# A change to a kernel

A Trainium2 kernel in Tile for eight cores. Each change is traced through the code before it is run; then its result is given, and at the end why.

## The inputs

From the reference program:

~~~python
kernel_name = 'mk_adaln_d1_jaxref_r4_297c4b'
~~~

The reference program's inputs, by name, type and shape, before any split over the cores:

~~~text
L0_attn_hidden_states: bfloat16 [2, 2048, 256]
L0_attn_ln_gamma: bfloat16 [256]
L0_attn_ln_beta: bfloat16 [256]
L0_attn_W_qkv: bfloat16 [768, 256]
L0_attn_b_qkv: bfloat16 [768]
L0_attn_W_out: bfloat16 [256, 256]
L0_attn_b_out: bfloat16 [256]
L0_ffn_gate_w: bfloat16 [8, 256]
L0_ffn_gate_b: bfloat16 [8]
L0_ffn_w1: bfloat16 [8, 256, 256]
L0_ffn_b1: bfloat16 [8, 256]
L0_ffn_w2: bfloat16 [8, 256, 256]
L0_ffn_b2: bfloat16 [8, 256]
L0_ffn_w3: bfloat16 [8, 256, 256]
L0_ffn_b3: bfloat16 [8, 256]
L0_c: bfloat16 [2, 256]
L0_wmod: bfloat16 [256, 1536]
~~~

## The kernel

This version passes the check below.

~~~python
import numpy as np
import concourse.bass as bass
import concourse.tile as tile
from concourse import mybir
from concourse.libnrt import (
    PhysicalAddress,
    get_dma_mask_from_physical,
    logical_to_physical_core_id,
)
from concourse.masks import make_identity
F32 = mybir.dt.float32
BF = mybir.dt.bfloat16
U32 = mybir.dt.uint32
ALU = mybir.AluOpType
ACTF = mybir.ActivationFunctionType
ET = mybir.EngineType
EPS = 1e-5
VW = 17
SLOT = 1024 + 4 * 16 * VW
BLOCKS = [(t, 0, 128) for t in range(4)]
def input_shard_spec():
    return {
        "L0_attn_hidden_states": ("core_a", ("core_b", "hbm"), None),
        "L0_c": ("core_a", None),
    }
def _phys(arm, r):
    chip = arm.logical - arm.logical % 8
    return logical_to_physical_core_id(chip + r, arm.node_id_4, trn_type="TRN2")
def _engines(mask, n, taken=0):
    mine = [e for e in range(16) if (mask & ~taken) >> e & 1][:n]
    assert len(mine) == n
    return sum(1 << e for e in mine)
def kernel(tc, ins, outs):
    nc = tc.nc
    V, S, P, T = nc.vector, nc.scalar, nc.gpsimd, nc.tensor
    g = lambda n: ins["L0_" + n]
    x_d, c_d, wmod_d = g("attn_hidden_states"), g("c"), g("wmod")
    out_d = outs[0]
    nb = len(BLOCKS)
    with (
        tc.sbuf_pool(name="sb", bufs=1) as sb,
        tc.sbuf_pool(name="wk", bufs=2) as wk,
        tc.psum_pool(name="ps", bufs=1) as ps,
    ):
        rot = [6, 7]
        def bank(k, shape, dt=F32, name="bk"):
            return ps.tile(shape, dt, offset=2048 * k, name=name)
        def otile(shape, dt=F32):
            rot.append(rot.pop(0))
            return bank(rot[-1], shape, dt, "o")
        res = sb.tile([128, 4, 256], BF, name="res")
        gbuf = sb.tile([128, 4, 8, 256], BF, name="gbuf")
        cc = sb.tile([128, 2], BF, name="cc")
        nc.scalar.dma_start(out=cc[:], in_=c_d[0].rearrange("(c p) -> p c", p=128))
        xt = sb.tile([128, 4, 256], BF, name="xt")
        nc.sync.dma_start(out=xt[:], in_=x_d[0].rearrange("(t p) f -> p t f", p=128))
        wm = sb.tile([128, 2, 512], BF, name="wm")
        wm2 = sb.tile([128, 2, 1024], BF, name="wm2")
        wmv = wmod_d[:, :].rearrange("(c p) n -> p c n", p=128)
        nc.sync.dma_start(out=wm[:], in_=wmv[:, :, 0:512])
        wqkv = sb.tile([128, 6, 256], BF, name="wqkv")
        nc.scalar.dma_start(out=wqkv[:], in_=g("attn_W_qkv")[:, :].rearrange("(n p) f -> p n f", p=128))
        pcol = sb.tile([128, 10], BF, name="pcol")
        nc.sync.dma_start(out=pcol[:, 0:2], in_=g("attn_ln_gamma")[:].rearrange("(c p) -> p c", p=128))
        nc.sync.dma_start(out=pcol[:, 2:4], in_=g("attn_ln_beta")[:].rearrange("(c p) -> p c", p=128))
        nc.sync.dma_start(out=pcol[:, 4:10], in_=g("attn_b_qkv")[:].rearrange("(c p) -> p c", p=128))
        tab = np.zeros((128, 10), np.float32)
        par = (np.arange(128) // 16) % 2
        tab[:, 0] = 0.25 * (par == 0)
        tab[:, 1] = 0.25 * (par == 1)
        tab[:, 2:10] = np.arange(8)
        tab_d = nc.inline_tensor(tab)
        ct = sb.tile([128, 10], F32, name="ct")
        nc.sync.dma_start(ct[:], tab_d[:])
        nc.sync.dma_start(out=wm2[:], in_=wmv[:, :, 512:1536])
        wo = sb.tile([128, 2, 256], BF, name="wo")
        nc.sync.dma_start(out=wo[:], in_=g("attn_W_out")[:, :].rearrange("(n p) f -> p n f", p=128))
        rows = sb.tile([24, 256], BF, name="rows")
        nc.sync.dma_start(out=rows[0:8, :], in_=g("ffn_gate_w")[:, :])
        nc.sync.dma_start(out=rows[8:16, :], in_=g("ffn_b1")[:, :])
        nc.sync.dma_start(out=rows[16:24, :], in_=g("ffn_b2")[:, :])
        bo = sb.tile([128, 256], BF, name="bo")
        nc.sync.dma_start(out=bo[:], in_=g("attn_b_out")[:].partition_broadcast(128))
        gateb = sb.tile([128, 8], BF, name="gateb")
        nc.sync.dma_start(out=gateb[:], in_=g("ffn_gate_b")[:].partition_broadcast(128))
        b3 = sb.tile([8, 256], BF, name="b3")
        nc.sync.dma_start(out=b3[:], in_=g("ffn_b3")[:, :])
        w1 = sb.tile([128, 8, 2, 256], BF, name="w1")
        w2 = sb.tile([128, 8, 2, 256], BF, name="w2")
        w3 = sb.tile([128, 8, 2, 256], BF, name="w3")
        order = tc.manual_schedule(engines={ET.PE, ET.Activation, ET.DVE, ET.Pool})
        order.__enter__()
        warm = sb.tile([128, 1], F32, name="warm")
        V.memset(warm[:], 0.0)
        S.activation(warm[:], warm[:], ACTF.Exp)
        nhalf = sb.tile([128, 4], F32, name="nhalf")
        V.memset(nhalf[:], -0.5)
        idb = sb.tile([128, 128], BF, name="idb")
        make_identity(nc, idb[:])
        kv0 = sb.tile([128, SLOT], BF, name="kv0")
        kvr = [sb.tile([128, SLOT], BF, name=f"kvr{d}") for d in range(3)]
        def vslot(t):
            return t[:, 1024:SLOT].rearrange("p (t h e) -> p t h e", t=4, h=16)
        P.memset(vslot(kv0)[:, :, :, 16:17], 1.0)
        idf = sb.tile([128, 128], F32, name="idf")
        make_identity(nc, idf[:])
        def rstd(dst, var, sl=slice(0, 128)):
            n = dst.shape[1]
            P.tensor_scalar(dst, var, EPS, None, op0=ALU.add)
            P.tensor_tensor(dst, dst, nhalf[sl, 0:n], op=ALU.pow)
        mv = sb.tile([128, 4, 2], F32, name="mv")
        rs = sb.tile([128, 4], F32, name="rs")
        def ln_stats(dst_mv, src):
            st = wk.tile([128, 6], F32, name="st", bufs=4)
            V.bn_stats(out=st[:], in_=src)
            V.bn_aggr(out=dst_mv, in_=st[:])
        for t in range(2):
            ln_stats(mv[:, t, :], xt[:, t, :])
        rstd(rs[:, 0:2], mv[:, 0:2, 1])
        ex = wk.tile([128, 2], F32, name="ex")
        S.activation(ex[:], cc[:], ACTF.Exp, scale=-1.0)
        V.tensor_scalar(ex[:], ex[:], 1.0, None, op0=ALU.add)
        V.reciprocal(ex[:], ex[:])
        sf = sb.tile([128, 2], F32, name="sf")
        V.tensor_tensor(sf[:], ex[:], cc[:], op=ALU.mult)
        sbc = sb.tile([128, 2, 2, 128], BF, name="sbc")
        V.tensor_copy(sbc[:, 0], sf[:].unsqueeze(2).to_broadcast([128, 2, 128]))
        shi = sbc[:, 0, :, 0]
        for t in range(2, 4):
            ln_stats(mv[:, t, :], xt[:, t, :])
        rstd(rs[:, 2:4], mv[:, 2:4, 1])
        colsa = sb.tile([128, 10], F32, name="colsa")
        V.tensor_copy(colsa[:], pcol[:])
        sa = sb.tile([128, 256], F32, name="sa")
        c1 = sb.tile([128, 256], F32, name="c1")
        pms = [bank(6, [128, 256], name="pm"), bank(7, [128, 256], name="pm")]
        for half in (1, 0):
            for k in range(2):
                T.matmul(pms[half][:], lhsT=sbc[:, 0, k, :], rhs=wm[:, k, half * 256 : half * 256 + 256], start=k == 0, stop=k == 1)
        ns = {}
        for t in (2, 3):
            nm1 = wk.tile([128, 1], F32, name="nm1", bufs=2)
            ns[t] = wk.tile([128, 256], F32, name="n1", bufs=2)
            P.tensor_scalar(nm1[:], mv[:, t, 0:1], rs[:, t : t + 1], -1.0, op0=ALU.mult, op1=ALU.mult)
            S.activation(ns[t][:], xt[:, t, :], ACTF.Identity, bias=nm1[:], scale=rs[:, t : t + 1])
        V.tensor_scalar(c1[:], pms[1][:], 1.0, None, op0=ALU.add)
        S.copy(sa[:], pms[0][:])
        wT = sb.tile([128, 2, 768], BF, name="wT")
        wTr = sb.tile([128, 2, 512], BF, name="wTr")
        pw = [bank(c, [128, 768], BF, "pw") for c in range(2)]
        for c in range(2):
            for n in range(6):
                T.transpose(pw[c][:, n * 128 : n * 128 + 128], wqkv[:, n, c * 128 : c * 128 + 128], idb[:])
        for c in range(2):
            S.activation(wT[:, c, :], pw[c][:], ACTF.Copy, scale=colsa[:, c : c + 1])
        h = sb.tile([128, 4, 256], F32, name="h")
        ys = sb.tile([128, 4, 256], BF, name="ys")
        xnT = sb.tile([128, 2, 4, 128], BF, name="xnT")
        qp = sb.tile([128, 2, 4, 2, 128], BF, name="qp")
        bqc = sb.tile([128, 2], F32, name="bqc")
        mv2s, rs2s, nm2s = {}, {}, {}
        def stats(t):
            if t >= 2:
                P.tensor_tensor(ns[t][:], ns[t][:], c1[:], op=ALU.mult)
                yield
                P.tensor_tensor(h[:, t, :], ns[t][:], sa[:], op=ALU.add)
            else:
                tmp = wk.tile([128, 256], F32, name="tmp")
                V.scalar_tensor_tensor(tmp[:], xt[:, t, :], mv[:, t, 0:1], c1[:], op0=ALU.subtract, op1=ALU.mult)
                V.scalar_tensor_tensor(h[:, t, :], tmp[:], rs[:, t : t + 1], sa[:], op0=ALU.mult, op1=ALU.add)
            yield
        def stats2(t):
            mv2s[t] = mv2 = wk.tile([128, 2], F32, name="mv2", bufs=4)
            rs2s[t] = rs2 = wk.tile([128, 1], F32, name="rs2", bufs=4)
            nm2s[t] = nm2 = wk.tile([128, 1], F32, name="nm2", bufs=4)
            ln_stats(mv2[:], h[:, t, :])
            rstd(rs2[:], mv2[:, 1:2])
            if t < 3:
                P.tensor_scalar(nm2[:], mv2[:, 0:1], rs2[:], -1.0, op0=ALU.mult, op1=ALU.mult)
        def norm2(t):
            if t < 3:
                S.activation(ys[:, t, :], h[:, t, :], ACTF.Identity, bias=nm2s[t][:], scale=rs2s[t][:])
            else:
                V.tensor_scalar(ys[:, t, :], h[:, t, :], mv2s[t][:, 0:1], rs2s[t][:], op0=ALU.subtract, op1=ALU.mult)
        def turn(t):
            pt = bank(2 if t == 0 else 7, [128, 256], BF, "pt")[:]
            for c in range(2):
                T.transpose(pt[:, c * 128 : c * 128 + 128], ys[:, t, c * 128 : c * 128 + 128], idb[:])
            V.tensor_copy(xnT[:, :, t, :], pt.rearrange("p (c q) -> p c q", c=2))
        def q_mm(t, pq):
            for n in range(2):
                for c in range(2):
                    T.matmul(pq[:, n * 128 : n * 128 + 128], lhsT=wT[:, c, n * 128 : n * 128 + 128],
                             rhs=xnT[:, c, t, :], start=c == 0, stop=c == 1)
        def q_evac(t, pq):
            for n in range(2):
                V.scalar_tensor_tensor(
                    qp[:, n, t], pq[:, n * 128 : n * 128 + 128].unsqueeze(1).to_broadcast([128, 2, 128]),
                    bqc[:, n : n + 1], ct[:, 0:2].unsqueeze(2).to_broadcast([128, 2, 128]),
                    op0=ALU.add, op1=ALU.mult)
        pkvs = {}
        def proj(t):
            if t == 0:
                pkvs["q"] = pq = bank(4, [128, 256], name="pq")
                q_mm(0, pq[:])
            pkvs[t] = pk, pv = bank((3, 0, 6, 6)[t], [128, 256], name="pk"), bank((5, 1, 5, 5)[t], [128, 256], name="pv")
            for n in range(2):
                for c in range(2):
                    T.matmul(pk[:, n * 128 : n * 128 + 128], lhsT=wT[:, c, 256 + n * 128 : 384 + n * 128],
                             rhs=xnT[:, c, t, :], start=c == 0, stop=c == 1)
            for c in range(2):
                T.matmul(pv[:], lhsT=xnT[:, c, t, :], rhs=wT[:, c, 512:768], start=c == 0, stop=c == 1)
        def k_evac(t):
            (S.copy if t == 0 else V.tensor_copy)(kv0[:, 0:1024].rearrange("p (n q) -> p n q", n=2)[:, :, t * 128 : t * 128 + 128],
                          pkvs[t][0][:].rearrange("p (n q) -> p n q", n=2))
        def v_evac(t):
            (S.copy if t < 2 else V.tensor_copy)(
                vslot(kv0)[:, t, :, 0:16], pkvs[t][1][:].rearrange("p (h d) -> p h d", h=16))
        cctx = tc.collective(replica_groups=[list(range(8))], shared_outs=[k[:] for k in kvr] + [gbuf[:]], sems=3 + nb)
        cx = cctx.__enter__()
        def send():
            for arm in tc.SwitchCoreId([ET.Pool]):
                me = arm.logical % 8
                taken = 0
                for d in range(1, 4):
                    ph = _phys(arm, me ^ d)
                    m = _engines(get_dma_mask_from_physical(arm.pa.phys, ph), 5, taken)
                    taken |= m
                    pa = PhysicalAddress.from_phys(ph)
                    cx.remote_dma_fused([bass.RemoteDMATransfer(
                        dma_engine_mask=m, srcs=[kv0[:]],
                        dsts=[bass.Dst(kvr[d - 1][:], rid=pa.rid, pnc=pa.pnc, write_sem=cx.sems[d - 1].sem)])])
            for d in range(3):
                cx.wait_inc(cx.sems[d], 5, acquire=[kvr[d][:]])
        def slot(kt):
            return kv0[:] if kt < 4 else kvr[kt // 4 - 1][:]
        def kslot(n, kt):
            j = kt % 4
            return slot(kt)[:, n * 512 + j * 128 : n * 512 + j * 128 + 128]
        cols = sb.tile([128, 2, 24], F32, name="cols")
        ga = sb.tile([128, 256], F32, name="ga")
        gb = sb.tile([128, 256], F32, name="gb")
        modc = sb.tile([128, 4], F32, name="modc")
        woT = sb.tile([128, 2, 256], BF, name="woT")
        boe = sb.tile([128, 256], F32, name="boe")
        base = sb.tile([128, 4, 256], F32, name="base")
        def setup():
            for w, nm in ((w1, "ffn_w1"), (w2, "ffn_w2"), (w3, "ffn_w3")):
                P.tensor_copy(w[0:1, 0, 0, 0:1], kvr[2][0:1, 0:1])
                nc.sync.dma_start(out=w[:], in_=g(nm)[:, :, :].rearrange("e (c p) o -> p e c o", p=128))
            V.tensor_tensor(sbc[:, 1], sf[:].unsqueeze(2).to_broadcast([128, 2, 128]), sbc[:, 0], op=ALU.subtract)
            for t in range(1, 4):
                pq = otile([128, 256])
                q_mm(t, pq[:])
                q_evac(t, pq[:])
                yield 0
            pm2 = otile([128, 2, 256])
            for i, off in enumerate((0, 768)):
                for k in range(4):
                    T.matmul(pm2[:, i], lhsT=sbc[:, k // 2, k % 2, :], rhs=wm2[:, k % 2, off : off + 256], start=k == 0, stop=k == 3)
            src = wk.tile([128, 2, 256], F32, name="gsrc")
            V.tensor_copy(src[:], pm2[:])
            sg = wk.tile([128, 2, 256], F32, name="sg")
            V.tensor_scalar(sg[:], src[:], 0.0, 2.0, op0=ALU.is_ge, op1=ALU.mult)
            V.tensor_scalar(sg[:], sg[:], -1.0, None, op0=ALU.add)
            V.scalar_tensor_tensor(src[:], src[:], -1.0, src[:], op0=ALU.mult, op1=ALU.max)
            for i, dst in enumerate((ga, gb)):
                V.scalar_tensor_tensor(dst[:], src[:, i], 0.25, sg[:, i], op0=ALU.max, op1=ALU.mult)
            yield 0
            pv = otile([128, 2, 256], BF)
            for c in range(2):
                for n in range(2):
                    T.transpose(pv[:, c, n * 128 : n * 128 + 128], wqkv[:, 4 + n, c * 128 : c * 128 + 128], idb[:])
            V.tensor_copy(wTr[:, :, 256:512], pv[:])
            yield 0
            woN = sb.tile([128, 2, 256], BF, name="woN")
            pw = otile([128, 2, 256], BF)
            for c in range(2):
                for n in range(2):
                    T.transpose(pw[:, c, n * 128 : n * 128 + 128], wo[:, n, c * 128 : c * 128 + 128], idb[:])
            V.tensor_copy(woN[:], pw[:])
            yield 0
            pbv = otile([128, 2])
            for n in range(2):
                for c in range(2):
                    T.matmul(pbv[:, n : n + 1], lhsT=wTr[:, c, 256 + n * 128 : 384 + n * 128], rhs=pcol[:, 2 + c : 3 + c],
                             start=c == 0, stop=c == 1)
            bvc = sb.tile([128, 2], F32, name="bvc")
            V.tensor_tensor(bvc[:], pbv[:], colsa[:, 8:10], op=ALU.add)
            bvb = sb.tile([128, 2, 128], BF, name="bvb")
            V.tensor_copy(bvb[:], bvc[:].unsqueeze(2).to_broadcast([128, 2, 128]))
            yield 1
            pb = otile([128, 256])
            for c in range(2):
                T.matmul(pb[:], lhsT=bvb[:, c, :], rhs=woN[:, c, :], start=c == 0, stop=c == 1)
            V.tensor_tensor(boe[:], pb[:], bo[:], op=ALU.add)
            for t in range(4):
                P.tensor_tensor(base[:, t, :], h[:, t, :], boe[:], op=ALU.add)
                P.tensor_tensor(base[:, t, :], base[:, t, :], ga[:], op=ALU.mult)
                P.tensor_tensor(base[:, t, :], base[:, t, :], xt[:, t, :], op=ALU.add)
            yield 0
            pw = otile([128, 2, 256], BF)
            for c in range(2):
                for n in range(2):
                    src = wo[:, n, :].rearrange("o (t r e) -> o r t e", t=2, r=4)[:, 2 * c : 2 * c + 2]
                    tmp = wk.tile([128, 2, 2, 32], BF, name="wtmp", bufs=4)
                    V.tensor_copy(tmp[:], src)
                    T.transpose(pw[:, c, n * 128 : n * 128 + 128], tmp[:].rearrange("p a b c -> p (a b c)"), idb[:])
            V.tensor_copy(woT[:], pw[:])
            yield 0
            pt = otile([128, 2, 24], BF)
            for c in range(2):
                T.transpose(pt[:, c, :], rows[:, c * 128 : c * 128 + 128], idb[0:24, 0:24])
            V.tensor_copy(cols[:], pt[:])
            yield 0
            pc = otile([128, 4])
            for j in range(4):
                off = 256 + 128 * j
                for k in range(2):
                    T.matmul(pc[:, j : j + 1], lhsT=wm2[:, k, off : off + 128], rhs=shi[:, k : k + 1], start=k == 0, stop=k == 1)
            V.tensor_copy(modc[:, 0:2], pc[:, 0:2])
            V.tensor_scalar(modc[:, 2:4], pc[:, 2:4], 1.0, None, op0=ALU.add)
        sent = []
        def flush_out(b):
            blk, p0, nq = BLOCKS[b]
            inc = sent[b]
            cx.wait_inc(cx.sems[3 + b], inc, acquire=[gbuf[p0 : p0 + nq, blk]])
            od = out_d[:, :, :].rearrange("a (r b p) f -> b p (a r) f", r=4, p=128)
            nc.sync.dma_start(out=od[blk][p0 : p0 + nq], in_=gbuf[p0 : p0 + nq, blk])
        def post(b, last):
            blk, p0, nq = BLOCKS[b]
            sl = slice(p0, p0 + nq)
            cT = wk.tile([128, 4, 128], BF, name="cT")
            V.tensor_copy(cT[:, :, 0:nq], ctx[:, 0 : 4 * nq].rearrange("p (r q) -> p r q", r=4))
            yield 1
            tp = otile([128, 16, 32], BF)
            for r in range(4):
                T.transpose(tp[sl, 4 * r : 4 * r + 4, :].rearrange("p a b -> p (a b)"), cT[:, r, 0:nq], idb[:])
            rden = wk.tile([128, 16], F32, name="rden")
            V.reciprocal(rden[sl], tp[sl, :, 16])
            cn = wk.tile([128, 16, 16], BF, name="cn")
            V.tensor_tensor(cn[sl], tp[sl, :, 0:16], rden[sl].unsqueeze(2).to_broadcast([nq, 16, 16]), op=ALU.mult)
            yield 1
            tp2 = otile([128, 2, 128], BF)
            cnf = cn[sl].rearrange("p a b -> p (a b)")
            for c in range(2):
                T.transpose(tp2[:, c, 0:nq], cnf[:, c * 128 : c * 128 + 128], idb[sl, sl])
            cnT = wk.tile([128, 2, 128], BF, name="cnT")
            V.tensor_copy(cnT[:, :, 0:nq], tp2[:, :, 0:nq])
            yield 1
            ao = otile([128, 256])
            for c in range(2):
                T.matmul(ao[sl], lhsT=cnT[:, c, 0:nq], rhs=woT[:, c, :], start=c == 0, stop=c == 1)
            x1 = wk.tile([128, 256], F32, name="x1")
            V.tensor_tensor(x1[sl], ao[sl], ga[sl], op=ALU.mult)
            V.tensor_tensor(x1[sl], x1[sl], base[sl, blk, :], op=ALU.add)
            mv = wk.tile([128, 2], F32, name="mvp")
            st = wk.tile([128, 6], F32, name="stp")
            V.bn_stats(out=st[sl], in_=x1[sl])
            V.bn_aggr(out=mv[sl], in_=st[sl])
            rs = wk.tile([128, 1], F32, name="rsp")
            rstd(rs[sl], mv[sl, 1:2], sl)
            z = wk.tile([128, 256], F32, name="z")
            V.tensor_scalar(z[sl], x1[sl], mv[sl, 0:1], rs[sl], op0=ALU.subtract, op1=ALU.mult)
            yield 1
            yield 1
            zt = otile([128, 2, 128])
            for c in range(2):
                T.transpose(zt[:, c, 0:nq], z[sl, c * 128 : c * 128 + 128], idf[sl, sl])
            h2f = wk.tile([128, 2, 128], F32, name="h2f")
            h2 = wk.tile([128, 2, 128], BF, name="h2")
            for c in range(2):
                V.tensor_scalar(h2f[:, c, 0:nq], zt[:, c, 0:nq], modc[:, 2 + c : 3 + c], modc[:, c : c + 1],
                                op0=ALU.mult, op1=ALU.add)
            V.tensor_copy(h2[:, :, 0:nq], h2f[:, :, 0:nq])
            yield 1
            acc = wk.tile([128, 256], F32, name="acc")
            cw = wk.tile([128, 8], F32, name="cw")
            cwT = wk.tile([8, 128], BF, name="cwT")
            ep = 256 // nq
            def layer(p, w, src, bcol):
                po = otile([128, ep, 2, nq])
                for j in range(ep):
                    for o in range(2):
                        for c in range(2):
                            T.matmul(po[:, j, o, :], lhsT=w[:, p * ep + j, c, o * 128 : o * 128 + 128],
                                     rhs=src(j)[:, c, 0:nq], start=c == 0, stop=c == 1)
                dst = wk.tile([128, ep, 2, nq], BF, name="hid", bufs=6)
                for j in range(ep):
                    for o in range(2):
                        bias = cols[:, o, bcol + p * ep + j : bcol + p * ep + j + 1]
                        if last and o:
                            S.activation(dst[:, j, o, :], po[:, j, o, :], ACTF.Relu, bias=bias)
                        else:
                            V.tensor_scalar(dst[:, j, o, :], po[:, j, o, :], bias, 0.0, op0=ALU.add, op1=ALU.max)
                return dst
            def layer3(e, srcs):
                po = otile([128, 2, 256])
                for j in range(2):
                    for c in range(2):
                        T.matmul(po[sl, j], lhsT=srcs[j][:, c, :], rhs=w3[:, e + j, c, :], start=c == 0, stop=c == 1)
                for j in range(2):
                    V.scalar_tensor_tensor(acc[sl], po[sl, j], cw[sl, e + j : e + j + 1], acc[sl], op0=ALU.mult, op1=ALU.add)
            def gate():
                lgp = otile([128, 8])
                for c in range(2):
                    T.matmul(lgp[sl], lhsT=h2f[:, c, 0:nq], rhs=cols[:, c, 0:8], start=c == 0, stop=c == 1)
                lg = wk.tile([128, 8], F32, name="lg")
                V.tensor_tensor(lg[sl], lgp[sl], gateb[sl], op=ALU.add)
                mx = wk.tile([128, 8], F32, name="mx")
                V.max(out=mx[sl], in_=lg[sl])
                ix = wk.tile([128, 8], U32, name="ix")
                V.max_index(out=ix[sl], in_max=mx[sl], in_values=lg[sl])
                ixf = wk.tile([128, 2], F32, name="ixf")
                V.tensor_copy(ixf[sl], ix[sl, 0:2])
                nm = wk.tile([128, 1], F32, name="nm")
                V.tensor_scalar(nm[sl], mx[sl, 0:1], -1.0, None, op0=ALU.mult)
                pe = wk.tile([128, 8], F32, name="pe")
                den = wk.tile([128, 1], F32, name="den")
                S.activation(pe[sl], lg[sl], ACTF.Exp, bias=nm[sl], accum_out=den[sl])
                return pe, den, ixf
            def gate2(pe, den, ixf):
                V.reciprocal(den[sl], den[sl])
                V.tensor_scalar(pe[sl, 0:2], pe[sl, 0:2], den[sl], None, op0=ALU.mult)
                m2 = wk.tile([128, 8], F32, name="m2")
                V.tensor_scalar(cw[sl], ct[sl, 2:10], ixf[sl, 0:1], pe[sl, 0:1], op0=ALU.is_equal, op1=ALU.mult)
                V.tensor_scalar(m2[sl], ct[sl, 2:10], ixf[sl, 1:2], pe[sl, 1:2], op0=ALU.is_equal, op1=ALU.mult)
                cwb = wk.tile([128, 8], BF, name="cwb")
                V.tensor_tensor(cw[sl], cw[sl], m2[sl], op=ALU.add)
                V.tensor_copy(cwb[sl], cw[sl])
                return cwb
            h1, hh2 = {}, {}
            np_ = 8 // ep
            gt = gate()
            yield 0
            for p in range(np_ + 2):
                if p < np_:
                    h1[p] = layer(p, w1, lambda j: h2[:], 8)
                    yield 0
                if p == 0:
                    cwb = gate2(*gt)
                if 1 <= p < np_ + 1:
                    hh2[p - 1] = layer(p - 1, w2, lambda j: h1[p - 1][:, j], 16)
                    yield 0
                if p == 1:
                    cwp = otile([8, 128], BF)
                    T.transpose(cwp[:, 0:nq], cwb[sl], idb[sl, sl])
                    V.tensor_copy(cwT[:, 0:nq], cwp[:, 0:nq])
                    yield 0
                if p == 2:
                    pz = otile([128, 256])
                    T.matmul(pz[sl], lhsT=cwT[:, 0:nq], rhs=b3[:], start=True, stop=True)
                    V.tensor_copy(acc[sl], pz[sl])
                    yield 0
                if 2 <= p:
                    for k in range(0, ep, 2):
                        layer3((p - 2) * ep + k, [hh2[p - 2][:, k], hh2[p - 2][:, k + 1]])
                        yield 0
            V.tensor_tensor(acc[sl], acc[sl], gb[sl], op=ALU.mult)
            V.tensor_tensor(res[sl, blk, :], acc[sl], x1[sl], op=ALU.add)
            sent.append(cx.remote_dma_broadcast_einops(
                gbuf[sl, blk], res[sl, blk, :], remote_sem=cx.sems[3 + b], repeat="R p f -> S p R f"))
            if b:
                flush_out(b - 1)
            if last:
                flush_out(b)
        jobs = []
        for b, (t, p0, nq) in enumerate(BLOCKS):
            w = 128 // nq
            jobs += [(b, kt, tuple(range(r, r + w))) for kt in range(16) for r in range(0, 4, w)]
        units = []
        for b in range(nb):
            mine = [j for j in jobs if j[0] == b]
            while mine:
                n = 2 if len(units) % 2 or len(mine) == 4 else 3
                units.append(mine[:n])
                mine = mine[n:]
        side = [setup()]
        def qk(u, js):
            sp = bank(3 * (u % 2), [128, 1024 if u % 2 else 1536], name="sp")
            cur = [[] for _ in js]
            for jj, (b, kt, rr) in enumerate(js):
                t, p0, nq = BLOCKS[b]
                for k, r in enumerate(rr):
                    for n in range(2):
                        o = jj * 512 + k * 4 * nq + n * 2 * nq
                        cur[jj].append((sp[:, o : o + 2 * nq].rearrange("p (a q) -> p a q", a=2),
                                        kslot(n, kt)[32 * r : 32 * r + 32, :],
                                        qp[32 * r : 32 * r + 32, n, t, :, p0 : p0 + nq]))
            for m in range(max(len(c) for c in cur)):
                for c in cur:
                    if m < len(c):
                        T.matmul(c[m][0], lhsT=c[m][1], rhs=c[m][2], start=True, stop=True)
            return sp
        def pvm(js, pt):
            for jj, (b, kt, rr) in enumerate(js):
                t, p0, nq = BLOCKS[b]
                for k, r in enumerate(rr):
                    for ii in range(4):
                        hd = 8 * (ii // 2) + 2 * r + ii % 2
                        o = jj * 512 + k * 4 * nq + ii * nq
                        T.matmul(ctx[32 * ii : 32 * ii + VW, r * nq : r * nq + nq],
                                 lhsT=vslot(slot(kt))[:, kt % 4, hd, :], rhs=pt[:, o : o + nq],
                                 start=kt == 0 and r == 0, stop=kt == 15, skip_group_check=True)
                if kt == 15 and rr[-1] == 3:
                    gen = post(b, b == nb - 1)
                    side.append(gen)
                    next(gen)
                    return True
        def step(budget):
            while side and budget > 0:
                try:
                    budget -= 1
                    if next(side[0]):
                        return
                except StopIteration:
                    side.pop(0)
        pend = []
        def unit(u):
            js = units[u]
            sp = qk(u, js)
            pt = wk.tile([128, 1536], BF, name="pt", bufs=6)
            n = 512 * len(js)
            S.activation(pt[:, 0:n], sp[:, 0:n], ACTF.Exp)
            if u % 2 == 0 and u > 4:
                while len(pend) > 1:
                    if pvm(*pend.pop(0)):
                        break
            if u > 4:
                step(1)
            pend.append((js, pt))
        st = [stats(t) for t in range(4)]
        next(st[0])
        next(st[2])
        stats2(0)
        next(st[1])
        next(st[2])
        stats2(1)
        next(st[3])
        norm2(0)
        for c in range(2):
            S.copy(wTr[:, c, 0:256], pw[c][:, 0:256])
        turn(0)
        pb0 = bank(7, [128, 2], name="pb0")
        for n in range(2):
            for c in range(2):
                T.matmul(pb0[:, n : n + 1], lhsT=wTr[:, c, n * 128 : n * 128 + 128], rhs=pcol[:, 2 + c : 3 + c],
                         start=c == 0, stop=c == 1)
        proj(0)
        norm2(1)
        stats2(2)
        next(st[3])
        V.tensor_tensor(bqc[:], pb0[:], colsa[:, 4:6], op=ALU.add)
        q_evac(0, pkvs["q"][:])
        k_evac(0)
        turn(1)
        proj(1)
        v_evac(0)
        stats2(3)
        norm2(2)
        k_evac(1)
        v_evac(1)
        unit(0)
        turn(2)
        proj(2)
        k_evac(2)
        v_evac(2)
        norm2(3)
        unit(1)
        turn(3)
        proj(3)
        k_evac(3)
        v_evac(3)
        send()
        ctx = bank(5, [128, 512], name="ctx")
        V.memset(ctx[:], 0.0)
        for u in range(2, len(units)):
            unit(u)
        for p in pend:
            pvm(*p)
        rot[:] = [6, 7, 0, 1, 2, 3, 4]
        while side:
            step(100)
        order.__exit__(None, None, None)
        cctx.__exit__(None, None, None)
~~~

## The check

Each version is built for the chip and then run in the instruction-level simulator with its race detector on. The run must end, and the outputs must be finite and agree with the reference within bounds. A version can fail by a data race, a semaphore race, a deadlock, NaN or inf, wrong values, a read of memory that it has not written, or a refusal by the build. The simulator fills memory that was never written with NaN and refuses most reads of bytes that still belong to an earlier tile. Tile gives a tile its slot at its first write; tiles of one tag take their slots in the order in which the code first writes them, while other ready work may be reordered; a deadlock over slots is found when the kernel is built.

## Change 1, to the kernel above

~~~diff
--- before.py
+++ after.py
@@ -17,7 +17,7 @@
 EPS = 1e-5
 VW = 17
 SLOT = 1024 + 4 * 16 * VW
-BLOCKS = [(t, 0, 128) for t in range(4)]
+BLOCKS = [(0, 0, 128), (1, 0, 128), (2, 0, 128), (3, 0, 64), (3, 64, 64)]
 def input_shard_spec():
     return {
         "L0_attn_hidden_states": ("core_a", ("core_b", "hbm"), None),
@@ -240,13 +240,14 @@
         cols = sb.tile([128, 2, 24], F32, name="cols")
         ga = sb.tile([128, 256], F32, name="ga")
         gb = sb.tile([128, 256], F32, name="gb")
+        gbb = sb.tile([128, 256], BF, name="gbb")
         modc = sb.tile([128, 4], F32, name="modc")
         woT = sb.tile([128, 2, 256], BF, name="woT")
         boe = sb.tile([128, 256], F32, name="boe")
         base = sb.tile([128, 4, 256], F32, name="base")
         def setup():
             for w, nm in ((w1, "ffn_w1"), (w2, "ffn_w2"), (w3, "ffn_w3")):
-                P.tensor_copy(w[0:1, 0, 0, 0:1], kvr[2][0:1, 0:1])
+                P.tensor_copy(w[0:1, 0, 0, 0:1], kvr[0][0:1, 0:1])
                 nc.sync.dma_start(out=w[:], in_=g(nm)[:, :, :].rearrange("e (c p) o -> p e c o", p=128))
             V.tensor_tensor(sbc[:, 1], sf[:].unsqueeze(2).to_broadcast([128, 2, 128]), sbc[:, 0], op=ALU.subtract)
             for t in range(1, 4):
@@ -306,7 +307,7 @@
                     tmp = wk.tile([128, 2, 2, 32], BF, name="wtmp", bufs=4)
                     V.tensor_copy(tmp[:], src)
                     T.transpose(pw[:, c, n * 128 : n * 128 + 128], tmp[:].rearrange("p a b c -> p (a b c)"), idb[:])
-            V.tensor_copy(woT[:], pw[:])
+            V.tensor_tensor(woT[:], pw[:], ga[:].unsqueeze(1).to_broadcast([128, 2, 256]), op=ALU.mult)
             yield 0
             pt = otile([128, 2, 24], BF)
             for c in range(2):
@@ -320,6 +321,12 @@
                     T.matmul(pc[:, j : j + 1], lhsT=wm2[:, k, off : off + 128], rhs=shi[:, k : k + 1], start=k == 0, stop=k == 1)
             V.tensor_copy(modc[:, 0:2], pc[:, 0:2])
             V.tensor_scalar(modc[:, 2:4], pc[:, 2:4], 1.0, None, op0=ALU.add)
+            V.tensor_copy(gbb[:], gb[:])
+            V.tensor_tensor(b3[:], b3[:], gbb[0:8], op=ALU.mult)
+            yield 1
+            for e in range(8):
+                V.tensor_tensor(w3[:, e], w3[:, e], gbb[:].unsqueeze(1).to_broadcast([128, 2, 256]), op=ALU.mult)
+                yield 1
         sent = []
         def flush_out(b):
             blk, p0, nq = BLOCKS[b]
@@ -327,11 +334,13 @@
             cx.wait_inc(cx.sems[3 + b], inc, acquire=[gbuf[p0 : p0 + nq, blk]])
             od = out_d[:, :, :].rearrange("a (r b p) f -> b p (a r) f", r=4, p=128)
             nc.sync.dma_start(out=od[blk][p0 : p0 + nq], in_=gbuf[p0 : p0 + nq, blk])
-        def post(b, last):
+        tail = []
+        def post(b):
             blk, p0, nq = BLOCKS[b]
             sl = slice(p0, p0 + nq)
             cT = wk.tile([128, 4, 128], BF, name="cT")
-            V.tensor_copy(cT[:, :, 0:nq], ctx[:, 0 : 4 * nq].rearrange("p (r q) -> p r q", r=4))
+            src = ctx[:, 0 : 4 * nq].rearrange("p (r q) -> p r q", r=4)
+            V.tensor_copy(cT[:, :, 0:nq], src)
             yield 1
             tp = otile([128, 16, 32], BF)
             for r in range(4):
@@ -341,6 +350,7 @@
             cn = wk.tile([128, 16, 16], BF, name="cn")
             V.tensor_tensor(cn[sl], tp[sl, :, 0:16], rden[sl].unsqueeze(2).to_broadcast([nq, 16, 16]), op=ALU.mult)
             yield 1
+            yield 1
             tp2 = otile([128, 2, 128], BF)
             cnf = cn[sl].rearrange("p a b -> p (a b)")
             for c in range(2):
@@ -351,26 +361,26 @@
             ao = otile([128, 256])
             for c in range(2):
                 T.matmul(ao[sl], lhsT=cnT[:, c, 0:nq], rhs=woT[:, c, :], start=c == 0, stop=c == 1)
-            x1 = wk.tile([128, 256], F32, name="x1")
-            V.tensor_tensor(x1[sl], ao[sl], ga[sl], op=ALU.mult)
-            V.tensor_tensor(x1[sl], x1[sl], base[sl, blk, :], op=ALU.add)
+            x1 = wk.tile([128, 256], F32, name="x1", bufs=3)
+            V.tensor_tensor(x1[sl], ao[sl], base[sl, blk, :], op=ALU.add)
             mv = wk.tile([128, 2], F32, name="mvp")
             st = wk.tile([128, 6], F32, name="stp")
             V.bn_stats(out=st[sl], in_=x1[sl])
             V.bn_aggr(out=mv[sl], in_=st[sl])
             rs = wk.tile([128, 1], F32, name="rsp")
-            rstd(rs[sl], mv[sl, 1:2], sl)
+            V.tensor_scalar(rs[sl], mv[sl, 1:2], EPS, None, op0=ALU.add)
+            P.tensor_tensor(rs[sl], rs[sl], nhalf[sl, 0:1], op=ALU.pow)
+            yield 1
+            yield 1
             z = wk.tile([128, 256], F32, name="z")
             V.tensor_scalar(z[sl], x1[sl], mv[sl, 0:1], rs[sl], op0=ALU.subtract, op1=ALU.mult)
             yield 1
-            yield 1
-            zt = otile([128, 2, 128])
-            for c in range(2):
-                T.transpose(zt[:, c, 0:nq], z[sl, c * 128 : c * 128 + 128], idf[sl, sl])
             h2f = wk.tile([128, 2, 128], F32, name="h2f")
             h2 = wk.tile([128, 2, 128], BF, name="h2")
             for c in range(2):
-                V.tensor_scalar(h2f[:, c, 0:nq], zt[:, c, 0:nq], modc[:, 2 + c : 3 + c], modc[:, c : c + 1],
+                zt = otile([128, 128])
+                T.transpose(zt[:, 0:nq], z[sl, c * 128 : c * 128 + 128], idf[sl, sl])
+                V.tensor_scalar(h2f[:, c, 0:nq], zt[:, 0:nq], modc[:, 2 + c : 3 + c], modc[:, c : c + 1],
                                 op0=ALU.mult, op1=ALU.add)
             V.tensor_copy(h2[:, :, 0:nq], h2f[:, :, 0:nq])
             yield 1
@@ -378,6 +388,7 @@
             cw = wk.tile([128, 8], F32, name="cw")
             cwT = wk.tile([8, 128], BF, name="cwT")
             ep = 256 // nq
+            count = [0]
             def layer(p, w, src, bcol):
                 po = otile([128, ep, 2, nq])
                 for j in range(ep):
@@ -386,10 +397,11 @@
                             T.matmul(po[:, j, o, :], lhsT=w[:, p * ep + j, c, o * 128 : o * 128 + 128],
                                      rhs=src(j)[:, c, 0:nq], start=c == 0, stop=c == 1)
                 dst = wk.tile([128, ep, 2, nq], BF, name="hid", bufs=6)
+                count[0] += 1
                 for j in range(ep):
                     for o in range(2):
                         bias = cols[:, o, bcol + p * ep + j : bcol + p * ep + j + 1]
-                        if last and o:
+                        if tail and count[0] % 2:
                             S.activation(dst[:, j, o, :], po[:, j, o, :], ACTF.Relu, bias=bias)
                         else:
                             V.tensor_scalar(dst[:, j, o, :], po[:, j, o, :], bias, 0.0, op0=ALU.add, op1=ALU.max)
@@ -400,7 +412,8 @@
                     for c in range(2):
                         T.matmul(po[sl, j], lhsT=srcs[j][:, c, :], rhs=w3[:, e + j, c, :], start=c == 0, stop=c == 1)
                 for j in range(2):
-                    V.scalar_tensor_tensor(acc[sl], po[sl, j], cw[sl, e + j : e + j + 1], acc[sl], op0=ALU.mult, op1=ALU.add)
+                    dst = res[sl, blk, :] if e + j == 7 else acc[sl]
+                    V.scalar_tensor_tensor(dst, po[sl, j], cw[sl, e + j : e + j + 1], acc[sl], op0=ALU.mult, op1=ALU.add)
             def gate():
                 lgp = otile([128, 8])
                 for c in range(2):
@@ -429,40 +442,39 @@
                 V.tensor_tensor(cw[sl], cw[sl], m2[sl], op=ALU.add)
                 V.tensor_copy(cwb[sl], cw[sl])
                 return cwb
+            def bias3(cwb):
+                cwp = otile([8, 128], BF)
+                T.transpose(cwp[:, 0:nq], cwb[sl], idb[sl, sl])
+                V.tensor_copy(cwT[:, 0:nq], cwp[:, 0:nq])
             h1, hh2 = {}, {}
             np_ = 8 // ep
+            h1[0] = layer(0, w1, lambda j: h2[:], 8)
             gt = gate()
-            yield 0
-            for p in range(np_ + 2):
+            yield 1
+            for p in range(1, np_ + 2):
                 if p < np_:
                     h1[p] = layer(p, w1, lambda j: h2[:], 8)
-                    yield 0
-                if p == 0:
+                    yield 1
+                if p == 1:
                     cwb = gate2(*gt)
-                if 1 <= p < np_ + 1:
+                if p < np_ + 1:
                     hh2[p - 1] = layer(p - 1, w2, lambda j: h1[p - 1][:, j], 16)
-                    yield 0
-                if p == 1:
-                    cwp = otile([8, 128], BF)
-                    T.transpose(cwp[:, 0:nq], cwb[sl], idb[sl, sl])
-                    V.tensor_copy(cwT[:, 0:nq], cwp[:, 0:nq])
-                    yield 0
+                    if p == 2:
+                        bias3(cwb)
+                    yield 1
                 if p == 2:
                     pz = otile([128, 256])
                     T.matmul(pz[sl], lhsT=cwT[:, 0:nq], rhs=b3[:], start=True, stop=True)
-                    V.tensor_copy(acc[sl], pz[sl])
-                    yield 0
+                    V.tensor_tensor(acc[sl], pz[sl], x1[sl], op=ALU.add)
                 if 2 <= p:
                     for k in range(0, ep, 2):
                         layer3((p - 2) * ep + k, [hh2[p - 2][:, k], hh2[p - 2][:, k + 1]])
-                        yield 0
-            V.tensor_tensor(acc[sl], acc[sl], gb[sl], op=ALU.mult)
-            V.tensor_tensor(res[sl, blk, :], acc[sl], x1[sl], op=ALU.add)
+                        yield 1
             sent.append(cx.remote_dma_broadcast_einops(
                 gbuf[sl, blk], res[sl, blk, :], remote_sem=cx.sems[3 + b], repeat="R p f -> S p R f"))
             if b:
                 flush_out(b - 1)
-            if last:
+            if b == nb - 1:
                 flush_out(b)
         jobs = []
         for b, (t, p0, nq) in enumerate(BLOCKS):
@@ -472,7 +484,7 @@
         for b in range(nb):
             mine = [j for j in jobs if j[0] == b]
             while mine:
-                n = 2 if len(units) % 2 or len(mine) == 4 else 3
+                n = 2 if len(units) % 2 or len(mine) in (2, 4) else 3
                 units.append(mine[:n])
                 mine = mine[n:]
         side = [setup()]
@@ -503,7 +515,7 @@
                                  lhsT=vslot(slot(kt))[:, kt % 4, hd, :], rhs=pt[:, o : o + nq],
                                  start=kt == 0 and r == 0, stop=kt == 15, skip_group_check=True)
                 if kt == 15 and rr[-1] == 3:
-                    gen = post(b, b == nb - 1)
+                    gen = post(b)
                     side.append(gen)
                     next(gen)
                     return True
@@ -579,7 +591,10 @@
         for p in pend:
             pvm(*p)
         rot[:] = [6, 7, 0, 1, 2, 3, 4]
+        tail.append(True)
         while side:
-            step(100)
+            for gen in list(side):
+                if next(gen, None) is None:
+                    side.remove(gen)
         order.__exit__(None, None, None)
         cctx.__exit__(None, None, None)
~~~

### Trace

1. Hunks in order.
 - `BLOCKS`: five entries, the last two (3,0,64) and (3,64,64). This reaches `nb`, `sems=3+nb`, jobs, units, `ctx` columns and partition slices.
 - `gbb`: a new [128,256] BF tile. The gate read for the weight DMAs moves from `kvr[2]` to `kvr[0]`.
 - `woT` is multiplied by `ga`; `b3` and `w3` are multiplied in place by `gbb`; nine more yields.
 - `post`: `last` is replaced by `tail`; two extra yields before the gate; no `ga` multiply on `ao`; `x1` gets bufs=3; eps moves to Vector; yields move; `zt` is split in two.
 - `layer` alternates engines by `count`; `layer3` writes `res` for expert 7; `bias3` becomes a function; the loop starts at p=1; `acc` starts from `pz` plus `x1`.
 - Unit split: `len(mine) in (2, 4)`. The tail becomes a round robin.

2. Units by hand. A 64-job block starting at even u takes 3,2 twelve times (60 jobs), then 4 remain at even: 2, then 2. That is 26 units, so blocks 0 to 2 use u=0 to 77. Block 3 has w=2, so 16×2=32 jobs; from u=78 it takes 3,2 six times (30), then 2 at even: 13 units, u=78 to 90. Block 4 starts at u=91 (odd): 2,3 six times, then 2 at odd: 13 units, u=91 to 103. Odd units never exceed 1024 columns, banks 3 and 4; even units stay within banks 0 to 2.

3. `qk` at nq=64: `o = jj*512 + k*4*nq + n*2*nq` gives 0,128,256,384, filling one bank exactly. `pvm` reads `pt[:, o:o+64]` at k*256+ii*64, with ii=2n+a, which matches the layout. Indices close.

4. Does the new job shape mix row tiles in one bank? In the old shape a job held one r, so each bank saw one row tile. Now bank jj receives r=0,0,1,1 (or 2,2,3,3), with lhsT at `32 * r : 32 * r + 32`. Per m the order is bank 0, bank 1, bank 2, so between the last r=0 write and the first r=1 write to bank 0 stand one or two matmuls on other banks. The Trainium skill's PSUM page warns that different row tiles may not write one bank at the same time, that software must separate them, and that a collision is an error on silicon. No wait stands between these writes; TensorE has queue order. The TensorE page states that matmuls start and end in program order, yet tiles run about 4 ns apart, so overlap is possible on the chip. Whether the simulator's detector models two same-engine row tiles cannot be read from the printed lines. This stays open as the main risk, of kind B.

5. `ctx` at nq=64: columns r*64 up to 256. `start=kt == 0 and r == 0` is met once per quadrant ii, by the first matmul issued there in the block; r=1 to 3 at kt=0 find clear bits and overwrite. Rows 17 to 31 of each quadrant keep the memset zeros. `post(3)` copies `ctx` inside `pvm` before any block 4 matmul into `ctx` is issued, and that copy names `ctx`, so Tile orders the overwrite. Closed by `next(gen)`.

6. Does setup finish before `post(0)` uses `woT`, `w3`, `b3`, `modc`? Setup yields: 3 (q), then 7 up to `cols`, then 1 after `b3`, then 8 for `w3`: 19, plus the stop. Steps run from u=5, one per unit, so the stop is met at u=24. `post(0)` is created at u=28, when unit 25 is popped, and it stands behind setup in `side` anyway. `qp` for t=1 is written at u=5, well before u=26.

7. Does the algebra hold? `woT` columns are output features, and `ga` varies along the same axis and is equal on all partitions, so `ao` arrives scaled; `base` already holds (h+boe)*ga+xt. `w3[:, e]` is [128,2,256] with the last axis output, and `gbb` broadcasts over c. `b3` uses `gbb[0:8]`, partition start 0 on both inputs. Then `acc` = pz + x1 plus experts 0 to 6, and expert 7 lands in `res`. The old `gb` multiply and x1 add are covered. The added cost is one bf16 rounding on weights, of the same size as the rounding of `cnT` and of the hidden tiles.

8. Gate read `kvr[0][0:1, 0:1]`: its bytes arrive by remote DMA, and `cx.wait_inc(cx.sems[d], 5, acquire=[kvr[d][:]])` for d=0 precedes in `send()`. The w DMAs overwrite the marked element after the copy, and the `w3` multiply names `w3`, so it waits on the DMA. Vector stalling there holds up nothing that the DMA needs, since Pool and the remote sends are already past.

9. `post` loop. nq=128: ep=2, np_=4; p=1 makes h1[1], hh2[0]; p=2 makes h1[2], hh2[1], bias, layer3(0); p=5 runs layer3(6). nq=64: ep=4, np_=2; p=1 makes h1[1], hh2[0]; p=2 makes hh2[1], bias, layer3(0), layer3(2); p=3 runs layer3(4), layer3(6). `cwb` exists at p=1 and `cwT` is written in `bias3` before `pz`. Every expert is used once.

10. Operands at partitions 64 to 127. `rs`, `nhalf`, `mv`, `x1`, `base`, `acc`, `cw`, `ct` all take `sl`, so two-input Vector instructions start in one quadrant. Transposes pair `cnf`, `z` and `cwb` with `idb[sl, sl]` or `idf[sl, sl]`, same row start. `ao[sl]`, `lgp[sl]`, `pz[sl]`, `tp[sl]` start at output partition 64, a legal column tile start under the skill's TensorE page. `pow` on Pool touches SBUF only. No two-PSUM-input instruction was added: the `woT` multiply, `ao` add and `pz` add each have one.

11. Could the tail lock up on slots? `post(2)` starts at u=80 and stops on its 21st next, at u=99. `post(3)`, created at u=92, takes nexts 2 to 5 at u=100 to 103. `post(4)` takes its first in the final `pvm`. The round robin therefore keeps `post(3)` four nexts ahead.
 - `hid`, 6 slots: `post(3)` writes at nexts 9 to 12; `post(4)`'s first is issued after `post(3)`'s next 13, when only hh2[0] and hh2[1] live. At most about four are held.
 - Two-slot tags serve two generators; `x1` has three slots.
 - `pt`, 6 slots: after a break at u=80, pend is [78,79], growing to four before u=82, plus one new: five.

12. PSUM slots. Each `otile` is filled and evacuated before the bank's next one is issued; in next 8 `zt` is read before its successor, and in next 9 `po` is evacuated before `lgp`. In the tail bank 5 is left out of `rot`, so `ctx` is untouched. `layer` gives a whole `po` to one engine, so Scalar and Vector do not share that bank.

13. `sent` order: `post(3)` stops four rounds before `post(4)`, so `sent[3]` precedes `sent[4]`. Block 4 calls `flush_out(3)`, then `flush_out(4)` through `b == nb - 1`. Semaphores 3 to 7 are one per block, and the `gbuf` halves are disjoint by partition. In the round robin, `next(gen, None) is None` is true only at the stop, because the generators yield 0 or 1.

14. Weighing. The counts, slots, order and algebra all close. The riskiest new access is the pair of row tiles written into one `sp` bank (step 4), for which only TensorE's program order stands, and which the printed lines do not settle for the simulator. Next, far behind, come refusals of fp32 matmuls at partition 64. The forecast is a pass, with a PSUM bank conflict the likeliest alternative.

Verdict before the run: it passes the check (chance of passing: 73 in 100).

### Result

The version failed with a data race.

~~~text
concourse.bass_interp.WorkerRaceCondition: Worker process crashed during simulation: 1 (exit code 1), 2 (exit code 1), 3 (exit code 1), 4 (exit code 1), 5 (exit code 1), 6 (exit code 1), 7 (exit code 1), 8 (exit code 1)
Worker 1 raised bass_rust.PsumBankConflict: PSUM bank conflict (core 0): PE WRITE(sp_3813) and the earlier PE WRITE(sp_3813) both use PSUM bank 0, partitions 0-31, and nothing orders them: the earlier instruction is PE instruction #2840 and engine PE is only synchronized with PE instructions through #2784. PSUM collision: two Tensor Engine matmuls from different row tiles (stationary operands at SBUF partitions 0 and 32, tiling mode 32x128) write the same PSUM bank quadrant (partitions 0-127 and 0-127) without ordering. The PE array runs different row tiles of one tiling mode concurrently; on  [cut]
Prior Instruction I-3817 :  PE Matmult out=[dt.float32@sp_3813_set+128:[[1536, 128], [1, 128]]] in=[dt.bfloat16@qp_226_set+1792:[[2048, 32], [128, 2], [1, 64]], dt.bfloat16@kv0_149_set+512:[[2112, 32], [1, 128]]] start_tensor_calc=True stop_tensor_calc=True tile_size=(32, 128) tile_position=(0, 0) ldweights=False  layer=timed_kernel
Current Instruction I-3820 :  PE Matmult out=[dt.float32@sp_3813_set+256:[[1536, 128], [1, 128]]] in=[dt.bfloat16@qp_226_set+66304:[[2048, 32], [128, 2], [1, 64]], dt.bfloat16@kv0_149_set+67584:[[2112, 32], [1, 128]]] start_tensor_calc=True stop_tensor_calc=True tile_size=(32, 128) tile_position=(32, 0) ldweights=False  layer=timed_kernel
Prior Instruction Traceback:
File "kernel.py", line 590, in kernel
unit(u)
File "kernel.py", line 533, in unit
sp = qk(u, js)
File "kernel.py", line 505, in qk
T.matmul(c[m][0], lhsT=c[m][1], rhs=c[m][2], start=True, stop=True)
~~~

## Trying a fix

Step 4 of the trace found this. The message names PE writes I-3817 and I-3820 into `sp_3813`, bank 0, partitions 0-31: columns 128 and 256, tile positions (0, 0) and (32, 0). PE is synchronized only through #2784, short of #2840. `tuple(range(r, r + w))` supplied both rows; one bank must receive one `r`, with two `kt` filling it.

~~~diff
--- before.py
+++ after.py
@@ -480,5 +480,5 @@
         for b, (t, p0, nq) in enumerate(BLOCKS):
             w = 128 // nq
-            jobs += [(b, kt, tuple(range(r, r + w))) for kt in range(16) for r in range(0, 4, w)]
+            jobs += [(b, tuple(range(kt, kt + w)), r) for kt in range(0, 16, w) for r in range(4)]
         units = []
         for b in range(nb):
@@ -492,7 +492,7 @@
             sp = bank(3 * (u % 2), [128, 1024 if u % 2 else 1536], name="sp")
             cur = [[] for _ in js]
-            for jj, (b, kt, rr) in enumerate(js):
+            for jj, (b, kk, r) in enumerate(js):
                 t, p0, nq = BLOCKS[b]
-                for k, r in enumerate(rr):
+                for k, kt in enumerate(kk):
                     for n in range(2):
                         o = jj * 512 + k * 4 * nq + n * 2 * nq
@@ -506,7 +506,7 @@
             return sp
         def pvm(js, pt):
-            for jj, (b, kt, rr) in enumerate(js):
+            for jj, (b, kk, r) in enumerate(js):
                 t, p0, nq = BLOCKS[b]
-                for k, r in enumerate(rr):
+                for k, kt in enumerate(kk):
                     for ii in range(4):
                         hd = 8 * (ii // 2) + 2 * r + ii % 2
@@ -515,5 +515,5 @@
                                  lhsT=vslot(slot(kt))[:, kt % 4, hd, :], rhs=pt[:, o : o + nq],
                                  start=kt == 0 and r == 0, stop=kt == 15, skip_group_check=True)
-                if kt == 15 and rr[-1] == 3:
+                if kt == 15 and r == 3:
                     gen = post(b)
                     side.append(gen)
~~~

Each `sp` bank now sees one row tile, and the half blocks keep 32 jobs and 13 units. In `ctx`, `kt` 0 with `r` 0 still comes first in every quadrant, and the last job is `kt` 14 and 15 with `r` 3, so `post` starts after the whole sum. Other half-block tiles use one row tile per bank. A hidden fault in the 64-partition broadcasts, or the added rounding of weights near a routing tie, remains possible; a pass is likelier. Chance of passing: 80 in 100.

The patched version passed the check.

The run confirms that with one `r` per job the bank conflict is gone and that values, slots and the 64-partition broadcasts pass. The patched version was not run on a chip. The patch cures the fault by regrouping the half-block jobs and adds no wait. It keeps five blocks, both halves and every other part of the change; the printed code shows no other place to mend.

## Why change 1 failed

The deciding rule is in the Trainium skill's PSUM page, and the message repeats it: matmuls from different row tiles may not write one bank quadrant at the same time, and software must order them. TensorE's queue order does not. Before the change each job held one `r`, so each bank of an `sp` tile had one row tile.

The skill page measured error 1004 for such pairs at four or more fp32 columns; these write 128. Whether this pair would overlap on a chip, with two matmuls between, this run does not show.

The trace in hindsight. Step 4 found the exact pair and the right rule, then left it open: "Whether the simulator's detector models two same-engine row tiles cannot be read from the printed lines." Step 14 turned that into a pass. The stated check covers data races, and the skill page gives the hazard as a hardware error needing software order. Step 4 itself noted that only queue order stood between the writes, so the finding was complete and should have set the forecast to a failure by a data race.

Step 11 holds: when the round robin begins `post(3)` has taken 5 nexts and `post(4)` 1, a lead of four. The list visits `post(3)` first, so `post(4)`'s next 9, its first `hid` write, follows `post(3)`'s next 13.

Step 7 undercounts its cost, without effect on the result: `V.tensor_copy(gbb[:], gb[:])` rounds the gate to bf16 before the products in `w3` and `b3` are rounded again.

The second worry, fp32 matmuls at partition 64, remains in the patched version, which passed.

To carry over. When a change packs several small-K matmuls into one PSUM bank, list each one's stationary start partition, its tiling mode and the quadrants it writes: different row tiles of one tiling mode that write one bank quadrant need a wait or an explicit drain between them, or separate banks, and TensorE's program order does not serve for that.
